# A change to a kernel

A Trainium2 kernel in raw Bass. Each change is traced through the code before it is run; then its result is given, and at the end why.

## The inputs

From the reference program:

~~~python
kernel_name = 'mk_dlrm_tower_d1_rec_r8_4d5736'
~~~

The reference program's inputs, by name, type and shape:

~~~text
dense_ctx: float32 [512, 16]
ids: int32 [512, 32]
tbl_0: float32 [1250, 256]
tbl_1: float32 [1000, 256]
tbl_2: float32 [1000, 256]
tbl_3: float32 [1250, 256]
tbl_4: float32 [1250, 256]
tbl_5: float32 [1000, 256]
tbl_6: float32 [1000, 256]
tbl_7: float32 [12500, 256]
tbl_8: float32 [1000, 256]
tbl_9: float32 [1000, 256]
tbl_10: float32 [1250, 256]
tbl_11: float32 [12500, 256]
tbl_12: float32 [1000, 256]
tbl_13: float32 [1000, 256]
tbl_14: float32 [1250, 256]
tbl_15: float32 [1000, 256]
tbl_16: float32 [1250, 256]
tbl_17: float32 [1250, 256]
tbl_18: float32 [12500, 256]
tbl_19: float32 [1000, 256]
tbl_20: float32 [1000, 256]
tbl_21: float32 [1250, 256]
tbl_22: float32 [1250, 256]
tbl_23: float32 [1000, 256]
tbl_24: float32 [1000, 256]
tbl_25: float32 [1000, 256]
tbl_26: float32 [12500, 256]
tbl_27: float32 [1000, 256]
tbl_28: float32 [12500, 256]
tbl_29: float32 [1250, 256]
tbl_30: float32 [12500, 256]
tbl_31: float32 [1250, 256]
W_top1: float32 [512, 512]
b_top1: float32 [512]
W_top2: float32 [512, 256]
b_top2: float32 [256]
W_top3: float32 [256, 1]
~~~

## The kernel

This version passes the check below.

~~~python
from contextlib import ExitStack
import concourse.bass as bass
from concourse import mybir
P = 128
F = 32
D = 256
B = 512
DENSE = 16
H1, H2 = 512, 256
KD = D // P
FH = 4
HOT_ROWS = 1000
HP, HC = 125, 8
HH = HC // 2
UNIT = 32
FS = P // UNIT
SLOTS = F // FS
PAIRS = SLOTS // 2
TILE = 128
TILES = B // TILE
UNITS = TILE // UNIT
HOT_B = B - TILE
EX = P // F
GROUPS = UNIT // EX
QJ = F // EX
N1, N2 = H1 // P, H2 // P
HI, LO = 0, 1
def dlrm_program(nc, tables, row_ids, row_base, hot_ids, hot_row_number, dense_t, identity,
                 w1, w1_dense, b1, w2, b2, w3, y):
    f32, f32r, i32 = mybir.dt.float32, mybir.dt.float32r, mybir.dt.int32
    ACT = mybir.ActivationFunctionType
    ALU = mybir.AluOpType
    with ExitStack() as ctx:
        def sb(name, shape, dt=f32):
            return ctx.enter_context(nc.sbuf_tensor(name, shape, dt))
        def ps(name, shape):
            return ctx.enter_context(nc.psum_tensor(name, shape, f32))
        def sem(name):
            return ctx.enter_context(nc.semaphore(name))
        ids_sb = sb("ids_sb", [P, TILES * UNITS * SLOTS], i32)
        base_sb = sb("base_sb", [P, TILES * UNITS * SLOTS], i32)
        row_idx = sb("row_idx", [P, TILES * UNITS * SLOTS], i32)
        tile_idx = sb("tile_idx", [P, UNITS * SLOTS], i32)
        hot_ids_sb = sb("hot_ids_sb", [HP, FH, HOT_B], i32)
        hot_row_sb = sb("hot_row_sb", [HP, HC])
        one_hot = sb("one_hot", [HP, 2, HC, HOT_B], f32r)
        hot_table = sb("hot_table", [HP, 2, 2, HC, D], f32r)
        hot_t = sb("hot_t", [P, KD, HOT_B, FH])
        ident = sb("ident", [P, P])
        emb = sb("emb", [P, UNITS * SLOTS, D])
        emb_t = sb("emb_t", [P, 2, 2, KD, UNIT, F], f32r)
        feat = sb("feat", [P, QJ, B])
        dense_sb = sb("dense_sb", [DENSE, B])
        w1_sb = sb("w1_sb", [P, QJ, H1])
        w1_dense_sb = sb("w1_dense_sb", [DENSE, H1])
        w2_sb = sb("w2_sb", [P, N1, H2])
        w3_sb = sb("w3_sb", [P, N2])
        b1_sb = sb("b1_sb", [P, N1])
        b2_sb = sb("b2_sb", [P, N2])
        h1 = sb("h1", [P, N1, TILE])
        h2 = sb("h2", [P, N2, TILE])
        y_sb = sb("y_sb", [1, B])
        def staged(f, half):
            words = HH * D
            place = w1_sb[0:HP, :, :].rearrange("p a b -> p (a b)")
            return place[:, (f % 2 * 2 + half) * words:(f % 2 * 2 + half + 1) * words]
        def hot_part(f, half, part):
            return hot_table[:, f % 2, part, half * HH:(half + 1) * HH, :].rearrange("p k d -> p (k d)")
        tr_ps = [ps(f"tr_ps{i}", [P, KD, UNIT, 2 * FS]) for i in range(2)]
        dots_ps = ps("dots_ps", [P, GROUPS, 2, P])
        top_ps = [ps(f"top_ps{i}", [P, 4, TILE]) for i in range(2)]
        def hot_ps(c):
            return top_ps[c][:, 0:HOT_B // TILE, :].rearrange("p a b -> p (a b)")
        ids_loaded = sem("ids_loaded")
        hot_row_loaded = sem("hot_row_loaded")
        hot_ids_loaded = [sem(f"hot_ids_loaded{f}") for f in range(FH)]
        table_loaded = [[sem(f"table_loaded{f}_{half}") for half in range(2)] for f in range(FH)]
        ident_loaded = sem("ident_loaded")
        weights_loaded = sem("weights_loaded")
        idx_based = sem("idx_based")
        idx_ready = sem("idx_ready")
        units_begun = sem("units_begun")
        gathered = [[sem(f"gathered{u}_{p}") for p in range(PAIRS)] for u in range(UNITS)]
        one_hot_ready = sem("one_hot_ready")
        hi_split = sem("hi_split")
        lo_split = sem("lo_split")
        hot_done = sem("hot_done")
        hot_copied = sem("hot_copied")
        transposed = sem("transposed")
        pair_hi = sem("pair_hi")
        pair_lo = sem("pair_lo")
        hot_hi = sem("hot_hi")
        hot_lo = sem("hot_lo")
        dots_done = sem("dots_done")
        hi_lo_out = sem("hi_lo_out")
        extracted = sem("extracted")
        l1_done = sem("l1_done")
        h1_ready = sem("h1_ready")
        l2_done = sem("l2_done")
        h2_ready = sem("h2_ready")
        l3_done = sem("l3_done")
        y_ready = sem("y_ready")
        y_stored = sem("y_stored")
        WEIGHT_LOADS = 7
        block = ctx.enter_context(nc.Block())
        @block.sync
        def _(sp):
            sp.dma_start(ids_sb[:], row_ids).then_inc(ids_loaded, 16)
            sp.dma_start(base_sb[:], row_base).then_inc(ids_loaded, 16)
            sp.dma_start(ident[:], identity).then_inc(ident_loaded, 16)
            sp.dma_start(hot_row_sb[:], hot_row_number).then_inc(hot_row_loaded, 16)
            for f in range(FH):
                sp.dma_start(hot_ids_sb[:, f, :], hot_ids[f].partition_broadcast(HP)).then_inc(hot_ids_loaded[f], 16)
                if f == 0:
                    sp.wait_ge(transposed, 1)
                if f >= 2:
                    sp.wait_ge(lo_split, 2 * (f - 1))
                first_row = tables.shape[0] - (FH - f) * HOT_ROWS
                table = tables[first_row:first_row + HOT_ROWS, :].rearrange("(p h k) d -> h p (k d)", h=2, k=HH)
                for half in range(2):
                    sp.dma_start(staged(f, half), table[half]).then_inc(table_loaded[f][half], 16)
            sp.dma_start(dense_sb[:], dense_t).then_inc(weights_loaded, 16)
            sp.dma_start(w1_dense_sb[:], w1_dense).then_inc(weights_loaded, 16)
            sp.dma_start(w2_sb[:], w2).then_inc(weights_loaded, 16)
            sp.dma_start(w3_sb[:], w3).then_inc(weights_loaded, 16)
            sp.dma_start(b1_sb[:], b1).then_inc(weights_loaded, 16)
            sp.dma_start(b2_sb[:], b2).then_inc(weights_loaded, 16)
            sp.wait_ge(lo_split, 2 * FH)
            sp.dma_start(w1_sb[:], w1).then_inc(weights_loaded, 16)
            sp.wait_ge(y_ready, TILES)
            sp.dma_start(y, y_sb[:]).then_inc(y_stored, 16)
            sp.wait_ge(y_stored, 16)
        @block.gpsimd
        def _(pool):
            def gather_tile(t, t_first):
                for u in range(UNITS):
                    pool.wait_ge(idx_ready, t * UNITS + u + 1)
                    if not t_first:
                        pool.wait_ge(transposed, ((t - 1) * UNITS + u + 1) * PAIRS)
                    pool.sem_inc(units_begun, 1)
                    for s in range(SLOTS if t_first else SLOTS - 1):
                        slot = u * SLOTS + s
                        nc.gpsimd.indirect_dma_start(
                            emb[:, slot, :], None, tables,
                            bass.IndirectOffsetOnAxis(tile_idx[:, slot:slot + 1], 0),
                        ).then_inc(gathered[u][s // 2], 16)
            gather_tile(0, True)
            with pool.Fori(1, TILES) as t:
                gather_tile(t, False)
        @block.tensor
        def _(pe):
            def select_hot(f, c):
                if c == 0:
                    pe.wait_ge(one_hot_ready, f + 1)
                if f > 0:
                    pe.wait_ge(hot_copied, (f - 1) * KD + c + 1)
                for half in range(2):
                    if c == 0:
                        pe.wait_ge(lo_split, 2 * f + half + 1)
                    for part in (HI, LO):
                        for k in range(half * HH, (half + 1) * HH):
                            last = nc.tensor.matmul(hot_ps(c), hot_table[:, f % 2, part, k, c * P:(c + 1) * P],
                                                    one_hot[:, f % 2, k, :], start=(part == HI and k == 0),
                                                    stop=(part == LO and k == HC - 1))
                last.then_inc(hot_done, 1)
            def transpose_pair(t, u, p, t_first=False):
                if p < PAIRS - 1:
                    pe.wait_ge(gathered[u][p], 32 * t + 32)
                else:
                    pe.wait_ge(gathered[u][p], 16 * t + 32)
                if not (t_first and u == 0 and p < 2):
                    pe.wait_ge(pair_lo, (t * UNITS + u) * PAIRS + p - 1)
                slots = (2 * p, 2 * p + 1) if p < PAIRS - 1 or t_first else (2 * p,)
                for s in slots:
                    for c in range(KD):
                        last = nc.tensor.transpose(tr_ps[p % 2][:, c, :, (s % 2) * FS:(s % 2 + 1) * FS],
                                                   emb[:, u * SLOTS + s, c * P:(c + 1) * P], ident[:])
                last.then_inc(transposed, 1)
            def products(n, u, hot=True):
                pe.wait_ge(pair_lo, (n + 1) * PAIRS)
                if hot:
                    pe.wait_ge(hot_lo, n - UNITS + 1)
                if not (isinstance(n, int) and n == 0):
                    pe.wait_ge(extracted, n)
                for g in range(GROUPS):
                    for c in range(KD):
                        group = emb_t[:, u % 2, :, c, g * EX:(g + 1) * EX, :].rearrange("p a e f -> p a (e f)")
                        last = nc.tensor.matmul(dots_ps[:, g, :, :], group[:, HI, :], group,
                                                start=(c == 0), stop=(c == KD - 1))
                last.then_inc(dots_done, 1)
            def layer1(t, m):
                if m == 0:
                    pe.wait_ge(extracted, (t + 1) * UNITS)
                if m >= 2:
                    pe.wait_ge(h1_ready, t * N1 + m - 1)
                out = top_ps[m % 2][:, m // 2, :]
                for j in range(QJ):
                    nc.tensor.matmul(out, w1_sb[:, j, m * P:(m + 1) * P], feat[:, j, bass.ds(t * TILE, TILE)],
                                     start=(j == 0), stop=False)
                last = nc.tensor.matmul(out, w1_dense_sb[:, m * P:(m + 1) * P], dense_sb[:, bass.ds(t * TILE, TILE)],
                                        start=False, stop=True)
                last.then_inc(l1_done, 1)
            def layer2(t):
                pe.wait_ge(h1_ready, (t + 1) * N1)
                for m in range(N2):
                    for k in range(N1):
                        last = nc.tensor.matmul(top_ps[m % 2][:, 2, :], w2_sb[:, k, m * P:(m + 1) * P],
                                                h1[:, k, :], start=(k == 0), stop=(k == N1 - 1))
                    last.then_inc(l2_done, 1)
            def layer3(t):
                pe.wait_ge(h2_ready, (t + 1) * N2)
                for k in range(N2):
                    last = nc.tensor.matmul(top_ps[0][0:1, 3, :], w3_sb[:, k:k + 1], h2[:, k, :],
                                            start=(k == 0), stop=(k == N2 - 1))
                last.then_inc(l3_done, 1)
            def first_tile():
                for u in range(UNITS):
                    transpose_pair(0, u, 0, True)
                    transpose_pair(0, u, 1, True)
                    if u > 0:
                        products(u - 1, u - 1, False)
                        select_hot(u - 1, 0)
                    transpose_pair(0, u, 2, True)
                    transpose_pair(0, u, 3, True)
                    if u > 0:
                        select_hot(u - 1, 1)
                for c in range(KD):
                    select_hot(FH - 1, c)
            def unit(t, u, hot_before=True):
                transpose_pair(t, u, 0)
                transpose_pair(t, u, 1)
                products(t * UNITS + u - 1, (u - 1) % UNITS, hot_before)
                if u == 1:
                    layer1(t - 1, 0)
                if u == 2:
                    layer1(t - 1, 2)
                if u == 3:
                    layer2(t - 1)
                transpose_pair(t, u, 2)
                transpose_pair(t, u, 3)
                if u == 1:
                    layer1(t - 1, 1)
                if u == 2:
                    layer1(t - 1, 3)
                if u == 3:
                    layer3(t - 1)
            pe.wait_ge(ident_loaded, 16)
            first_tile()
            unit(1, 0, False)
            pe.wait_ge(weights_loaded, WEIGHT_LOADS * 16)
            for u in range(1, UNITS):
                unit(1, u)
            with pe.Fori(2, TILES) as t:
                for u in range(UNITS):
                    unit(t, u)
            products(TILES * UNITS - 1, UNITS - 1)
            for m in range(N1):
                layer1(TILES - 1, m)
            layer2(TILES - 1)
            layer3(TILES - 1)
        def blocks_out(part, t, u, e):
            for q in range(EX):
                src = dots_ps[e * F:(e + 1) * F, :, part, e * F + q * QJ:e * F + (q + 1) * QJ]
                dst = feat[q * F:(q + 1) * F, :, bass.ds(t * TILE + u * UNIT, UNIT)]
                yield dst.rearrange("i j (g e) -> i g j e", e=EX)[:, :, :, e], src
        def pair_copies(part, u, p, t_first):
            n = 2 * FS if p < PAIRS - 1 or t_first else FS
            dst = emb_t[:, u % 2, part, :, :, 2 * p * FS:2 * p * FS + n]
            return dst.rearrange("p c e f -> p (c e) f"), tr_ps[p % 2][:, :, :, 0:n].rearrange("p c e f -> p (c e) f")
        def hot_view(part, u):
            return emb_t[:, u % 2, part, :, :, F - FH:F]
        def hot_unit(t, u):
            return hot_t[:, :, bass.ds((t - 1) * TILE + u * UNIT, UNIT), :]
        @block.scalar
        def _(act):
            def split_table(f):
                for half in range(2):
                    act.wait_ge(table_loaded[f][half], 16)
                    if f >= 2 and half == 0:
                        act.wait_ge(hot_done, (f - 1) * KD)
                    nc.scalar.copy(hot_part(f, half, HI), staged(f, half)).then_inc(hi_split, 1)
            def copy_hot(f, c):
                act.wait_ge(hot_done, f * KD + c + 1)
                nc.scalar.copy(hot_t[:, c, :, f], hot_ps(c)).then_inc(hot_copied, 1)
            def hi_pair(t, u, p, t_first=False):
                act.wait_ge(transposed, (t * UNITS + u) * PAIRS + p + 1)
                dst, src = pair_copies(HI, u, p, t_first)
                nc.scalar.copy(dst, src).then_inc(pair_hi, 1)
            def hi_hot(t, u):
                nc.scalar.copy(hot_view(HI, u), hot_unit(t, u)).then_inc(hot_hi, 1)
            def extract(n, t, u):
                act.wait_ge(dots_done, n + 1)
                for e in range(EX):
                    for dst, src in blocks_out(LO, t, u, e):
                        last = nc.scalar.copy(dst, src)
                    last.then_inc(hi_lo_out, 1)
            def relu1(t, m):
                act.wait_ge(l1_done, t * N1 + m + 1)
                nc.scalar.activation(h1[:, m, :], top_ps[m % 2][:, m // 2, :], ACT.Relu,
                                     bias=b1_sb[:, m:m + 1]).then_inc(h1_ready, 1)
            def relu2(t):
                for m in range(N2):
                    act.wait_ge(l2_done, t * N2 + m + 1)
                    nc.scalar.activation(h2[:, m, :], top_ps[m % 2][:, 2, :], ACT.Relu,
                                         bias=b2_sb[:, m:m + 1]).then_inc(h2_ready, 1)
            def copy_y(t):
                act.wait_ge(l3_done, t + 1)
                nc.scalar.copy(y_sb[:, bass.ds(t * TILE, TILE)], top_ps[0][0:1, 3, :]).then_inc(y_ready, 1)
            def first_tile():
                for u in range(UNITS):
                    hi_pair(0, u, 0, True)
                    hi_pair(0, u, 1, True)
                    if u > 0:
                        extract(u - 1, 0, u - 1)
                        copy_hot(u - 1, 0)
                    else:
                        split_table(0)
                    hi_pair(0, u, 2, True)
                    hi_pair(0, u, 3, True)
                    if u > 0:
                        copy_hot(u - 1, 1)
                    if u < UNITS - 1:
                        split_table(u + 1)
                for c in range(KD):
                    copy_hot(FH - 1, c)
            def unit(t, u):
                hi_pair(t, u, 0)
                hi_pair(t, u, 1)
                hi_hot(t, u)
                extract(t * UNITS + u - 1, t if u > 0 else t - 1, (u - 1) % UNITS)
                if u == 1:
                    relu1(t - 1, 0)
                if u == 2:
                    relu1(t - 1, 2)
                if u == 3:
                    relu2(t - 1)
                hi_pair(t, u, 2)
                hi_pair(t, u, 3)
                if u == 1:
                    relu1(t - 1, 1)
                if u == 2:
                    relu1(t - 1, 3)
                if u == 3:
                    copy_y(t - 1)
            first_tile()
            act.wait_ge(hot_copied, FH * KD)
            act.wait_ge(weights_loaded, WEIGHT_LOADS * 16)
            with act.Fori(1, TILES) as t:
                for u in range(UNITS):
                    unit(t, u)
            extract(TILES * UNITS - 1, TILES - 1, UNITS - 1)
            for m in range(N1):
                relu1(TILES - 1, m)
            relu2(TILES - 1)
            copy_y(TILES - 1)
        @block.vector
        def _(dve):
            def refill_indices(t, u):
                nc.vector.tensor_copy(tile_idx[:, u * SLOTS:(u + 1) * SLOTS],
                                      row_idx[:, bass.ds((t * UNITS + u) * SLOTS, SLOTS)]).then_inc(idx_ready, 1)
            def build_one_hot(f):
                dve.wait_ge(hot_ids_loaded[f], 16)
                if f >= 2:
                    dve.wait_ge(hot_done, (f - 1) * KD)
                for k in range(HC):
                    last = nc.vector.tensor_scalar(one_hot[:, f % 2, k, :], hot_ids_sb[:, f, :],
                                                   hot_row_sb[:, k:k + 1], None, ALU.is_equal)
                last.then_inc(one_hot_ready, 1)
            def split_table(f):
                for half in range(2):
                    dve.wait_ge(hi_split, 2 * f + half + 1)
                    nc.vector.tensor_tensor(hot_part(f, half, LO), staged(f, half),
                                            hot_part(f, half, HI).bitcast(f32), ALU.subtract).then_inc(lo_split, 1)
            def lo_pair(t, u, p, t_first=False):
                dve.wait_ge(pair_hi, (t * UNITS + u) * PAIRS + p + 1)
                dst, src = pair_copies(LO, u, p, t_first)
                hi, _ = pair_copies(HI, u, p, t_first)
                nc.vector.tensor_tensor(dst, src, hi.bitcast(f32), ALU.subtract).then_inc(pair_lo, 1)
            def lo_hot(t, u):
                dve.wait_ge(hot_hi, (t - 1) * UNITS + u + 1)
                nc.vector.tensor_tensor(hot_view(LO, u), hot_unit(t, u), hot_view(HI, u).bitcast(f32),
                                        ALU.subtract).then_inc(hot_lo, 1)
            def extract(n, t, u):
                for e in range(EX):
                    dve.wait_ge(hi_lo_out, n * EX + e + 1)
                    for dst, src in blocks_out(HI, t, u, e):
                        last = nc.vector.scalar_tensor_tensor(out=dst, in0=src, scalar=0.5, in1=dst,
                                                              op0=ALU.mult, op1=ALU.add)
                last.then_inc(extracted, 1)
            def unit(t, u, more):
                lo_pair(t, u, 0)
                lo_pair(t, u, 1)
                lo_hot(t, u)
                extract(t * UNITS + u - 1, t if u > 0 else t - 1, (u - 1) % UNITS)
                lo_pair(t, u, 2)
                lo_pair(t, u, 3)
                if more:
                    refill_indices(t + 1, u)
            def first_tile():
                for u in range(UNITS):
                    lo_pair(0, u, 0, True)
                    lo_pair(0, u, 1, True)
                    if u > 0:
                        extract(u - 1, 0, u - 1)
                    else:
                        split_table(0)
                    lo_pair(0, u, 2, True)
                    lo_pair(0, u, 3, True)
                    refill_indices(1, u)
                    if u < UNITS - 1:
                        split_table(u + 1)
                    if 2 <= u + 1 < FH:
                        build_one_hot(u + 1)
            dve.wait_ge(ids_loaded, 32)
            nc.vector.tensor_tensor(row_idx[:], ids_sb[:], base_sb[:], ALU.add).then_inc(idx_based, 1)
            dve.wait_ge(idx_based, 1)
            for u in range(UNITS):
                refill_indices(0, u)
            dve.wait_ge(hot_row_loaded, 16)
            build_one_hot(0)
            build_one_hot(1)
            first_tile()
            with dve.Fori(1, TILES - 1) as t:
                for u in range(UNITS):
                    unit(t, u, True)
            for u in range(UNITS):
                unit(TILES - 1, u, False)
            extract(TILES * UNITS - 1, TILES - 1, UNITS - 1)
def kernel(**inputs):
    import numpy as np
    import concourse.bacc as bacc
    from concourse.bass_utils import run_bass_kernel_spmd
    tables = [np.asarray(inputs[f"tbl_{f}"]) for f in range(F)]
    hot = [f for f in range(F) if tables[f].shape[0] == HOT_ROWS][:FH]
    order = [f for f in range(F) if f not in hot] + hot
    ids = np.asarray(inputs["ids"])
    row_ids = ids[:, order].reshape(TILES * UNITS, UNIT, SLOTS, FS).transpose(1, 3, 0, 2).reshape(P, -1)
    starts = np.cumsum([0] + [tables[f].shape[0] for f in order[:-1]]).astype(np.int32)
    row_base = np.broadcast_to(starts.reshape(SLOTS, FS).T[None, :, None, :], (UNIT, FS, TILES * UNITS, SLOTS))
    w_top1 = np.asarray(inputs["W_top1"])
    pairs = F * (F - 1) // 2
    slot = np.argsort(order)
    w1 = np.zeros((EX, F, QJ, H1), w_top1.dtype)
    for a, b in (np.triu_indices(F, k=1), np.triu_indices(F, k=1)[::-1]):
        w1[slot[b] // QJ, slot[a], slot[b] % QJ] = w_top1[:pairs]
    def chunks(w, n):
        return np.asarray(w).reshape(n, P, -1).transpose(1, 0, 2)
    arrays = {
        "tables": np.concatenate([tables[f] for f in order], axis=0),
        "row_ids": row_ids,
        "row_base": row_base.reshape(P, -1),
        "hot_ids": ids[TILE:, hot].T,
        "hot_row_number": np.arange(HOT_ROWS, dtype=np.float32).reshape(HP, HC),
        "dense_t": np.asarray(inputs["dense_ctx"]).T,
        "identity": np.eye(P, dtype=np.float32),
        "w1": w1.reshape(P, QJ, H1),
        "w1_dense": w_top1[pairs:],
        "b1": chunks(inputs["b_top1"], N1)[:, :, 0],
        "w2": chunks(inputs["W_top2"], N1),
        "b2": chunks(inputs["b_top2"], N2)[:, :, 0],
        "w3": chunks(inputs["W_top3"], N2)[:, :, 0],
    }
    arrays = {name: np.ascontiguousarray(a) for name, a in arrays.items()}
    nc = bacc.Bacc("TRN2", target_bir_lowering=False, num_devices=1)
    aps = {name: nc.dram_tensor(name, a.shape, mybir.dt.from_np(a.dtype), kind="ExternalInput").ap()
           for name, a in arrays.items()}
    y = nc.dram_tensor("y", (1, B), mybir.dt.float32, kind="ExternalOutput").ap()
    dlrm_program(nc, y=y, **aps)
    result = run_bass_kernel_spmd(nc, [arrays], core_ids=[0])
    return result.results[0]["y"].reshape(B, 1)
~~~

## The check

Each version is built for the chip and then run in the instruction-level simulator with its race detector on. The run must end, and the outputs must be finite and agree with the reference within bounds. A version can fail by a data race, a semaphore race, a deadlock, NaN or inf, wrong values, a read of memory that it has not written, or a refusal by the build. The simulator fills memory that was never written with NaN and refuses most reads of bytes that still belong to an earlier tile.

## Change 1, to the kernel above

~~~diff
--- before.py
+++ after.py
@@ -101,24 +101,28 @@
         l3_done = sem("l3_done")
         y_ready = sem("y_ready")
         y_stored = sem("y_stored")
-        WEIGHT_LOADS = 7
+        WEIGHT_LOADS = 6 + QJ
         block = ctx.enter_context(nc.Block())
         @block.sync
         def _(sp):
             sp.dma_start(ids_sb[:], row_ids).then_inc(ids_loaded, 16)
             sp.dma_start(base_sb[:], row_base).then_inc(ids_loaded, 16)
-            sp.dma_start(ident[:], identity).then_inc(ident_loaded, 16)
             sp.dma_start(hot_row_sb[:], hot_row_number).then_inc(hot_row_loaded, 16)
             for f in range(FH):
-                sp.dma_start(hot_ids_sb[:, f, :], hot_ids[f].partition_broadcast(HP)).then_inc(hot_ids_loaded[f], 16)
-                if f == 0:
-                    sp.wait_ge(transposed, 1)
+                if f < 2:
+                    sp.dma_start(hot_ids_sb[:, f, :], hot_ids[f].partition_broadcast(HP)).then_inc(hot_ids_loaded[f], 16)
+            for f in range(FH):
                 if f >= 2:
+                    sp.dma_start(hot_ids_sb[:, f, :], hot_ids[f].partition_broadcast(HP)).then_inc(hot_ids_loaded[f], 16)
                     sp.wait_ge(lo_split, 2 * (f - 1))
                 first_row = tables.shape[0] - (FH - f) * HOT_ROWS
                 table = tables[first_row:first_row + HOT_ROWS, :].rearrange("(p h k) d -> h p (k d)", h=2, k=HH)
                 for half in range(2):
+                    if f > 0:
+                        sp.wait_ge(transposed, (f - 1) * PAIRS + half + 2)
                     sp.dma_start(staged(f, half), table[half]).then_inc(table_loaded[f][half], 16)
+                if f == 0:
+                    sp.dma_start(ident[:], identity).then_inc(ident_loaded, 16)
             sp.dma_start(dense_sb[:], dense_t).then_inc(weights_loaded, 16)
             sp.dma_start(w1_dense_sb[:], w1_dense).then_inc(weights_loaded, 16)
             sp.dma_start(w2_sb[:], w2).then_inc(weights_loaded, 16)
@@ -126,7 +130,9 @@
             sp.dma_start(b1_sb[:], b1).then_inc(weights_loaded, 16)
             sp.dma_start(b2_sb[:], b2).then_inc(weights_loaded, 16)
             sp.wait_ge(lo_split, 2 * FH)
-            sp.dma_start(w1_sb[:], w1).then_inc(weights_loaded, 16)
+            for j in range(QJ):
+                sp.wait_ge(transposed, (UNITS - 1) * PAIRS + j)
+                sp.dma_start(w1_sb[:, j, :], w1[:, j, :]).then_inc(weights_loaded, 16)
             sp.wait_ge(y_ready, TILES)
             sp.dma_start(y, y_sb[:]).then_inc(y_stored, 16)
             sp.wait_ge(y_stored, 16)
@@ -188,7 +194,10 @@
                         last = nc.tensor.matmul(dots_ps[:, g, :, :], group[:, HI, :], group,
                                                 start=(c == 0), stop=(c == KD - 1))
                 last.then_inc(dots_done, 1)
-            def layer1(t, m):
+            def layer1_dense(t, m, start):
+                return nc.tensor.matmul(top_ps[m % 2][:, m // 2, :], w1_dense_sb[:, m * P:(m + 1) * P],
+                                        dense_sb[:, bass.ds(t * TILE, TILE)], start=start, stop=not start)
+            def layer1(t, m, dense_before=False):
                 if m == 0:
                     pe.wait_ge(extracted, (t + 1) * UNITS)
                 if m >= 2:
@@ -197,8 +206,7 @@
                 for j in range(QJ):
                     nc.tensor.matmul(out, w1_sb[:, j, m * P:(m + 1) * P], feat[:, j, bass.ds(t * TILE, TILE)],
                                      start=(j == 0), stop=False)
-                last = nc.tensor.matmul(out, w1_dense_sb[:, m * P:(m + 1) * P], dense_sb[:, bass.ds(t * TILE, TILE)],
-                                        start=False, stop=True)
+                last = layer1_dense(t, m, False)
                 last.then_inc(l1_done, 1)
             def layer2(t):
                 pe.wait_ge(h1_ready, (t + 1) * N1)
@@ -219,13 +227,10 @@
                     transpose_pair(0, u, 1, True)
                     if u > 0:
                         products(u - 1, u - 1, False)
-                        select_hot(u - 1, 0)
+                    select_hot(u, 0)
                     transpose_pair(0, u, 2, True)
                     transpose_pair(0, u, 3, True)
-                    if u > 0:
-                        select_hot(u - 1, 1)
-                for c in range(KD):
-                    select_hot(FH - 1, c)
+                    select_hot(u, 1)
             def unit(t, u, hot_before=True):
                 transpose_pair(t, u, 0)
                 transpose_pair(t, u, 1)
@@ -309,24 +314,24 @@
             def first_tile():
                 for u in range(UNITS):
                     hi_pair(0, u, 0, True)
+                    if u == 0:
+                        split_table(0)
                     hi_pair(0, u, 1, True)
                     if u > 0:
                         extract(u - 1, 0, u - 1)
-                        copy_hot(u - 1, 0)
-                    else:
-                        split_table(0)
+                    copy_hot(u, 0)
                     hi_pair(0, u, 2, True)
                     hi_pair(0, u, 3, True)
-                    if u > 0:
-                        copy_hot(u - 1, 1)
                     if u < UNITS - 1:
                         split_table(u + 1)
-                for c in range(KD):
-                    copy_hot(FH - 1, c)
+                    copy_hot(u, 1)
             def unit(t, u):
                 hi_pair(t, u, 0)
                 hi_pair(t, u, 1)
                 hi_hot(t, u)
+                if u == 0:
+                    hi_pair(t, u, 2)
+                    hi_pair(t, u, 3)
                 extract(t * UNITS + u - 1, t if u > 0 else t - 1, (u - 1) % UNITS)
                 if u == 1:
                     relu1(t - 1, 0)
@@ -334,8 +339,9 @@
                     relu1(t - 1, 2)
                 if u == 3:
                     relu2(t - 1)
-                hi_pair(t, u, 2)
-                hi_pair(t, u, 3)
+                if u > 0:
+                    hi_pair(t, u, 2)
+                    hi_pair(t, u, 3)
                 if u == 1:
                     relu1(t - 1, 1)
                 if u == 2:
@@ -391,26 +397,29 @@
                 lo_pair(t, u, 0)
                 lo_pair(t, u, 1)
                 lo_hot(t, u)
-                extract(t * UNITS + u - 1, t if u > 0 else t - 1, (u - 1) % UNITS)
+                if u > 0:
+                    extract(t * UNITS + u - 1, t, u - 1)
                 lo_pair(t, u, 2)
                 lo_pair(t, u, 3)
+                if u == 0:
+                    extract(t * UNITS - 1, t - 1, UNITS - 1)
                 if more:
                     refill_indices(t + 1, u)
             def first_tile():
                 for u in range(UNITS):
                     lo_pair(0, u, 0, True)
+                    if u == 0:
+                        split_table(0)
                     lo_pair(0, u, 1, True)
                     if u > 0:
                         extract(u - 1, 0, u - 1)
-                    else:
-                        split_table(0)
                     lo_pair(0, u, 2, True)
                     lo_pair(0, u, 3, True)
                     refill_indices(1, u)
                     if u < UNITS - 1:
                         split_table(u + 1)
-                    if 2 <= u + 1 < FH:
-                        build_one_hot(u + 1)
+                    if u + 2 < FH:
+                        build_one_hot(u + 2)
             dve.wait_ge(ids_loaded, 32)
             nc.vector.tensor_tensor(row_idx[:], ids_sb[:], base_sb[:], ALU.add).then_inc(idx_based, 1)
             dve.wait_ge(idx_based, 1)
~~~

### Trace

1. The diff, hunk by hunk.
- `WEIGHT_LOADS = 6 + QJ`: F=32, EX=4, so QJ=8 and the total is 14; semaphore `weights_loaded`.
- SP: `ident` load moved after table 0; `hot_ids` 0 and 1 issued first; `wait_ge(transposed, 1)` for f=0 dropped; new `transposed` waits for f>0.
- SP: `w1_sb` loaded in 8 slices with waits on `transposed`.
- PE: `layer1_dense` helper; `layer1` has an unused `dense_before`.
- PE `first_tile`: `select_hot(u, 0/1)` moved one unit earlier; tail removed.
- ACT `first_tile`: `split_table(0)` after pair 0; `copy_hot(u, ·)`; `split_table(u+1)` before `copy_hot(u, 1)`.
- ACT `unit`: for u=0, pairs 2 and 3 precede `extract`.
- DVE `unit`: the same for u=0; `first_tile`: `split_table(0)` earlier and `build_one_hot(u + 2)`.

2. WEIGHT_LOADS. Loads before w1: dense, w1_dense, w2, w3, b1, b2 = 6; w1 gives 8. Waits are for 14·16 = 224, the whole sum, so intermediate sums are never waited on. The count closes. `w1[:, j, :]` and `w1_sb[:, j, :]` are both [128, 512], fp32, 8 slices covering [P, 8, 512].

3. SP order. Queue: ids, base, hot_row, hot_ids 0, hot_ids 1; table 0 halves; ident; then f=1 half 0 `wait_ge(transposed, (1-1)*4+0+2)` = 2, half 1 waits 3. f=2: hot_ids 2, `lo_split>=2`, then transposed 6 and 7. f=3: `lo_split>=4`, transposed 10, 11. Then weights, `lo_split>=8`, w1 slices wait transposed 12..19.
Can transposed reach 19? The first tile yields 16, and unit(1,0) yields 20. PE's `weights_loaded` wait comes after `unit(1, 0, False)`. So 19 is reached at pair 2 of unit(1,0), provided that unit does not need weights. ACT, however, has `act.wait_ge(weights_loaded, 224)` before its Fori beginning at t=1. That is before `hi_pair(1, 0, 0)`.

4. Does PE reach transposed 19 without ACT's unit(1,0)? `transpose_pair(1,0,p)` waits `pair_lo >= (t*UNITS+u)*PAIRS + p - 1` = 16+p-1. For p=0: 15; p=1: 16; p=2: 17; p=3: 18. The first tile supplies pair_lo=16. So p=0 and p=1 run, giving transposed=18. Between them and p=2 stands `products(3, 3, False)`: pair_lo>=16 holds, extracted>=3 holds from the first tile. Then p=2 needs pair_lo 17, which is DVE's `lo_pair(1,0,0)`, which waits `pair_hi >= 17`, which is ACT's `hi_pair(1,0,0)`, behind `act.wait_ge(weights_loaded, 224)`.

5. The SP side again: `for j in range(QJ): sp.wait_ge(transposed, (UNITS - 1) * PAIRS + j)`; UNITS = TILE // UNIT = 128//32 = 4; FS = 128//32 = 4, SLOTS = 32//4 = 8, PAIRS = 4. So j=0:12, j=6: 18, j=7: 19. The slice j=7 waits for transposed>=19, so only 13 loads have been issued by then, and `weights_loaded` is at most 208 of 224.

6. Is there any other increment of `transposed`? Only `last.then_inc(transposed, 1)` in `transpose_pair`, one per call. The count after the first tile is 4·4 = 16; in unit(1,0), pairs 0 and 1 give 17 and 18. Pair 2, the nineteenth, is the one blocked. Could ACT produce pair_hi 17 sooner? `first_tile()` for ACT calls hi_pair for u 0..3, p 0..3: 16 increments. Then `act.wait_ge(hot_copied, FH * KD)` and the weights wait, and only then the Fori. The diff leaves those lines untouched. pair_lo is incremented only by `lo_pair`, each after its own pair_hi, so 17 needs the seventeenth pair_hi.

7. The cycle: SP waits transposed 19 → PE waits pair_lo 17 → DVE waits pair_hi 17 → ACT waits weights_loaded 224 → SP's last slice. Question: is PE's wait correctly 17 for p=2? `(t * UNITS + u) * PAIRS + p - 1` with t=1,u=0,p=2 = 16+1 = 17, not exempt since `t_first` is False. It is exact, because transposing pair 2 reuses `tr_ps[0]` that pair 0 occupied. The cycle has no exit.

8. Does an earlier fault occur? First-tile start: PE waits `ident_loaded`; SP issues ident without waits after table 0, so it arrives. ACT: hi_pair(0,0,0), split_table(0) waits table 0 only. PE pairs 0, 1 are exempt; `select_hot(0,0)` needs one_hot_ready 1 and lo_split 1, 2. DVE: build_one_hot(0), (1), then lo_pair(0), split_table(0): ACT's hi_split comes after pair_hi 1. No stall. Table 1 waits transposed 2 and 3; pair 2 needs pair_lo 1 and follows select_hot(0,0), which needs only table 0. Fine.
ACT u=0: hi_pair 1, `copy_hot(0,0)` waits hot_done 1; pairs 2 and 3; split_table(1); `copy_hot(0,1)` waits hot_done 2, from `select_hot(0, 1)`, which needs only hot_copied for f>0. Fine.

9. Middle trips. u=1: ACT split_table(2), half 0 waits `hot_done >= 2`, met; table 2 needs lo_split 2 and transposed 6, 7, met in unit 1. DVE after u=0 has `build_one_hot(2)` waiting `hot_done >= 2`, met by PE's select_hot(0,1). u=1 `build_one_hot(3)` waits hot_done 4, from select_hot(1,1), whose inputs are table 1 and one-hot 1. For PE select_hot(1,0): hot_copied>=1, met. select_hot(1,1): hot_copied>=2, after ACT's split_table(1) and copy_hot(0,1). ACT split_table(3) at u=2 waits hot_done 4 and table 3 (lo_split 4, transposed 10, 11), all before it. The last trip, u=3: select_hot(3,·) needs lo_split 8, supplied by DVE at u=2. No earlier cycle.

10. Overwrites before that point. w1 slices land in `w1_sb`, which held staging; `lo_split>=8` is DVE's last read of it, and hi_split precedes each lo_split. Table f=2 reuses slot 0 after lo_split 2; f=3 reuses slot 1 after lo_split 4. Those lines close it. Staging operands have one start quadrant (partition 0), and no compute operand has become a new form. `hot_table` slot reuse is still behind `hot_done`, and `one_hot` likewise. PSUM: `top_ps[c]` is written by select_hot(f,c) after hot_copied of f-1; ACT's copy_hot follows hot_done, so PE and ACT accesses of one bank stay ordered.

11. The reordered u=0 unit: the removal of extract before pairs 2, 3 touches `emb_t[:, 0]`, while products(3) reads `emb_t[:, 1]`; u=3 uses u%2=1. No conflict, and it is never reached in tile 1 anyway.

12. Weighing. The first tile runs through, and then four engines hold one another: SP's j=7 slice requires a nineteenth transpose pair, while ACT demands all 14 weight loads before copying the seventeenth. Every schedule meets it, since no increment lies outside the cycle. No race or space fault shows before it. The forecast is a deadlock, around the start of tile 1.

Verdict before the run: it deadlocks (chance of passing: 3 in 100).

### Result

The version deadlocked.

~~~text
DeadlockException: Deadlock detected!
simulate(): machine quiescent with 14 timeline(s) still parked — deadlock:
  Core 0: DVE waits for ACT, ACT waits for SP, SP waits for PE, PE waits for DVE.
  The program has branches, so an instruction said to be still to come may never run.
  Core 0: DVE is stuck at I-2189 (TensorTensor, kernel.py:384): pair_hi (Sem141) is 16 and must be >= 17. ACT I-1393 (TensorCopy, kernel.py:293) would add 1, but comes 3 instructions after I-1382, where ACT is stuck; 15 more instructions would add to it.
  Core 0: ACT is stuck at I-1382 (RegisterMove, just before kernel.py:293): weights_loaded (Sem115) is 208 and must be >= 224. SP I-98 (DMACopy, kernel.py:135) would add 16, but SP is stuck at it.
  Core 0: SP is stuck at I-98 (DMACopy, kernel.py:135): transposed (Sem140) is 18 and must be >= 19. PE I-672 (Matmult, kernel.py:182) would add 1, but comes 3 instructions after I-669, where PE is stuck; 29 more instructions would add to it.
  Core 0: PE is stuck at I-669 (Matmult, kernel.py:182): 
~~~

## Trying a fix

Steps 4, 5 and 7 found this cycle: SP at I-98 sees `transposed` 18, needs 19; ACT sees `weights_loaded` 208, needs 224; DVE sees `pair_hi` 16, needs 17. PE's number is cut. The last slice needs a count reachable without ACT's tile 1: at most 18.

~~~diff
--- before.py
+++ after.py
@@ -132,5 +132,5 @@
             sp.wait_ge(lo_split, 2 * FH)
             for j in range(QJ):
-                sp.wait_ge(transposed, (UNITS - 1) * PAIRS + j)
+                sp.wait_ge(transposed, (UNITS - 1) * PAIRS + j - 1)
                 sp.dma_start(w1_sb[:, j, :], w1[:, j, :]).then_inc(weights_loaded, 16)
             sp.wait_ge(y_ready, TILES)
~~~

The eight slices now wait for 11 to 18, and the message shows 18 reached with ACT parked. All 14 loads then give 224, so ACT can supply `pair_hi` 17. `lo_split` 8 still protects the staging bytes. The new risk lies in the reordered u=0 unit, not yet run: `products(3)` precedes pair 2 on PE, and ACT has `dots_done` 3 before overwriting `emb_t[:, 0]`. Both orders look closed, so passing is likely. Chance of passing: 93 in 100.

The patched version passed the check.

The run confirms that the cycle is gone and that the reordered u=0 unit holds in the simulator; the patched version was not run on a chip. The patch cures the fault: the last slice's gate, 18, opens without ACT's tile 1. Each slice's gate is one pair lower than in change 1. ACT still stands before its tile loop until all 14 loads land, though it reads only `b1_sb` and `b2_sb` of them, so its weight wait was another place to mend.

## Why change 1 failed

The deciding rule comes from code and message: a load that an engine's wait counts must not itself wait, directly or through other engines, for work which that engine does only after the wait. Before the change the single `w1` load waited only for `sp.wait_ge(lo_split, 2 * FH)`, met in the first tile. The Trainium skill's page on debugging hangs lists unsatisfiable semaphore waits as a cause, so a chip would hang too (not run).

The trace in hindsight. The forecast before the first run was right. Steps 3 to 7 decided it, and the recount agrees with them: 16 + 2 = 18 transposed pairs, 6 + 7 = 13 loads, 13·16 = 208. The result settles that no fault halted the run before tile 1, as steps 8 and 9 had traced. No second fault was named, and none showed: the patched version, which keeps the changes of steps 10 and 11, passed the check.

To carry over. When one load is split into slices gated on later progress, list every engine that waits for the total count, and check that the last slice's gate can open without anything that one of them does only after that wait.
